# A change to a kernel

A Trainium2 kernel in raw Bass. Each change is traced through the code before it is run; then its result is given, and at the end why.

## The inputs

From the reference program:

~~~python
kernel_name = 'mk_xattn_ffn_d2_seqx_r8_96eee0'
~~~

The reference program's inputs, by name, type and shape:

~~~text
x: float32 [8, 256, 128]
ctx_1024: float32 [8, 256, 128]
itok_BxS_8_8191: int32 [8, 256]
itok_BxS2_1_8191: int32 [8, 256]
mask_BxSxS2_if1: int32 [8, 256, 256]
L0_xattn_wq_w: float32 [128, 128]
L0_xattn_wq_b: float32 [128]
L0_xattn_wk_w: float32 [128, 128]
L0_xattn_wk_b: float32 [128]
L0_xattn_wv_w: float32 [128, 128]
L0_xattn_wv_b: float32 [128]
L0_xattn_wo_w: float32 [128, 128]
L0_xattn_wo_b: float32 [128]
L0_ffn_Wg: float32 [128, 8]
L0_ffn_bg: float32 [8]
L0_ffn_W1: float32 [8, 128, 512]
L0_ffn_b1: float32 [8, 512]
L0_ffn_W2: float32 [8, 512, 128]
L0_ffn_b2: float32 [8, 128]
L1_xattn_W_q: float32 [128, 128]
L1_xattn_W_k: float32 [128, 128]
L1_xattn_W_v: float32 [128, 128]
L1_xattn_W_o: float32 [128, 128]
L1_ffn_W_fc: float32 [512, 128]
L1_ffn_W_proj: float32 [128, 512]
~~~

## The kernel

This version passes the check below. Parts that the changes do not touch are left out, as marked.

~~~python
from contextlib import ExitStack
import numpy as np
import concourse.bass as bass
from concourse import mybir
F32 = mybir.dt.float32
F16 = mybir.dt.float16
BF16 = mybir.dt.bfloat16
I32 = mybir.dt.int32
U32 = mybir.dt.uint32
ALU = mybir.AluOpType
ACT = mybir.ActivationFunctionType
AX = mybir.AxisListType
P = 128
B, S, D, H = 8, 256, 128, 16
DH = D // H
QT = S // P
NT = B * QT
HG = 4
NG = H // HG
NE, HID = 8, 512
# ... lines 21 to 26 stand in the diff
QK = 16.0
SC = QK * QK
MROW = 64.0
# ... lines 30 to 38 left out
def constants():
    eye = np.eye(P, dtype=np.float32)
    before = np.triu(np.ones((P, P), np.float32), 1)
# ... lines 42 to 47 left out
    slope_col = np.tile(slopes.astype(np.float32), B)[:, None]
# ... lines 49 to 57 left out
def layer(index, sem):
    names = ["ctx_loaded", "norm_own", "xvar", "xrstd", "xn_ready", "xnT_done", "xnT_copied",
             "q_done", "q_copied", "k_done", "k_copied", "v_done", "v_copied", "q_hi", "q_lo",
             "k_hi", "k_lo", "k_rep", "q_tile", "p1_done", "max_done", "m_parts", "own",
             "mT_done", "mT_copied", "m_rows", "p2_done", "exp_done", "pv_done", "o_copied", "ot_done",
             "ot_norm", "o_rc", "aT_done", "aT_copied", "op_done", "x_added"]
    ly = {n: sem(f"L{index}_{n}") for n in names}
    ly.update(index=index, bias=index == 0, position=index == 1)
    if ly["position"]:
# ... lines 67 to 71 left out
def build(nc, t, out):
    with ExitStack() as ctx:
        def sb(name, shape, dt=F32):
            return ctx.enter_context(nc.sbuf_tensor(name, shape, dt))
        def psum(name, shape, dt=F32):
            return ctx.enter_context(nc.psum_tensor(name, shape, dt))
        def sem(name):
            return ctx.enter_context(nc.semaphore(name))
        X = sb("X", [P, NT + QT, D])
        eye = sb("eye", [P, P])
        eye16 = sb("eye16", [P, P], F16)
        rows = sb("rows", [P, 3])
        W = {}
        for L in range(2):
            for n in "qkvo":
                W[n, L] = sb(f"w{n}{L}", [P, D])
        qkb = sb("qkb", [P, 3])
        qkbs = sb("qkbs", [P, 2])
        vb = sb("vb", [P, D])
        ob = sb("ob", [P, D])
        ctxT = [sb(f"ctxT{i}", [P, S]) for i in range(2)]
        xn = [sb(f"xn{i}", [P, QT, D]) for i in range(2)]
# ... lines 94 to 96 left out
        rstd = sb("rstd", [P, QT])
        carried_v = sb("carried_v", [P, QT])
        mhalf = sb("mhalf", [P, NT])
        table_warm = sb("table_warm", [P, 1])
        warmed = sem("warmed")
        xnT = sb("xnT", [P, S])
        qf, kf = sb("qf", [P, S]), sb("kf", [P, S])
        q_hi = [sb(f"q_hi{i}", [P, S], F16) for i in range(2)]
        q_lo = [sb(f"q_lo{i}", [P, S], F16) for i in range(2)]
# ... lines 106 to 116 left out
        Pt = [sb(f"Pt{i}", [P, HG, QT * S]) for i in range(NG)]
# ... lines 118 to 120 left out
        attn = sb("attn", [P, QT, D])
# ... lines 122 to 137 left out
        mk = {n: sem(f"mask_{n}") for n in ("raw", "bias", "own", "count", "any")}
        layers = ly = [layer(0, sem), layer(1, sem)]
        loaded, loaded_x, loaded_late, pos_stored = sem("loaded"), sem("loaded_x"), sem("loaded_late"), sem("pos_stored")
        inited, zeroed = sem("inited"), sem("zeroed")
        N_LOADS, N_LOADS_X, N_LATE = 6, 4, 21
        N_PARTS_MADE = 8
        INIT_KEYS, INIT_TILES, INIT_SECOND, N_INIT = 15, 18, 23, 26
        pos_dram = nc.dram_tensor("pos_parts_dram", (B, H, KS, S), F16).ap()
        parts_made = sem("parts_made")
        w_ff = sb("w_ff", [P, W_BLOCKS, P])
        b1c = sb("b1c", [P, HC, NE])
        braw = sb("braw", [P, NE * D // P])
        brest = sb("brest", [P, NE * D // P])
        bparts = sb("bparts", [P, PARTS, NE * D // P], F16)
        b2rows = sb("b2rows", [P, NE * D], F16)
# ... lines 153 to 155 left out
        xn2 = Pt[2][:, :, :].rearrange("p i (t d) -> p (i t) d", d=D)
        before = sb("before", [P, P])
# ... lines 158 to 161 left out
        onehot = sb("onehot", [P, NT, NE])
# ... lines 163 to 165 left out
        gate = sb("gate", [P, NT])
# ... lines 167 to 187 left out
        xn_dram = nc.dram_tensor("normed_x", (NT * P, D), F32).ap()
        ys_dram = nc.dram_tensor("sorted_y", (SLOT_TILES * P, D), F32).ap()
# ... lines 190 to 194 left out
        xt = [sb(f"xt{i}", [P, D]) for i in range(XT_BUFS)]
        x_t = [sb(f"x_t{i}", [P, P]) for i in range(X_BUFS)]
# ... lines 197 to 207 stand in the diff
        wpr = sb("wpr", [P, HC, D])
        hr, h2 = ([Pt[n][:, 2 * i:2 * i + 2, :].rearrange("p a (k n) -> p (a k) n", k=QT) for i in range(2)]
# ... lines 210 to 221 stand in the diff
                slot_fn(s, s % 2, s)
        def keys_ahead(ly, s):
            return s == -2
        def exists(s, d):
            return s is None or 0 <= s + d < B
        def attention_on_tensor(pe, ly, masked, ffn=None):
# ... lines 228 to 244 left out
            def scores(b, i, nxt, cur):
                for hh in range(2):
                    h = 2 * i + hh
                    if nxt:
                        if h == 0:
                            pe.wait_ge(ly["q_tile"], 64 * (b + 2))
                            pe.wait_ge(ly["k_rep"], 48 * (b + 2))
                            if ly["position"]:
# ... lines 253 to 285 left out
            def slot_fn(b, par, s):
                new, nxt, cur, old, older = (exists(s, d) for d in (2, 1, 0, -1, -2))
                par1 = 1 - par
                if s == -1 and ly["bias"]:
                    pe.wait_ge(loaded_x, 16 * N_LOADS_X)
                    pe.matmul(M[1][:, 0:D], vb[:, :], W["o", 0][:, :], start=True, stop=True).then_inc(ly["vb_turned"], 1)
# ... lines 292 to 299 left out
                gate = s == B and ly["bias"]
# ... lines 301 to 318 left out
                if new:
                    pe.wait_ge(ly["xn_ready"], b + 3)
# ... lines 321 to 358 left out
                if cur:
                    if old:
                        pe.wait_ge(ly["x_added"], b)
# ... lines 362 to 382 left out
        def keys_on_scalar(act, ly, b, nxt):
# ... lines 384 to 386 left out
            act.activation(kf[:, :], M[0][:, 0:S], ACT.Identity, bias=qkbs[:, 1:2] if ly["bias"] else 0.0,
                           scale=QK).then_inc(ly["k_copied"], 1)
# ... lines 389 to 392 left out
            if b == -2:
                act.wait_ge(ly["k_hi"], 1)
                if ly["bias"]:
                    act.wait_ge(inited, INIT_TILES)
                for block in (0, 2):
                    act.dma_start(Kt[0][block:P:4, :, :], k_hi[:, :]).then_inc(ly["k_rep"], 16)
        def attention_on_scalar(act, ly, ffn=None):
            def o_copy(b, par):
                act.wait_ge(ly["pv_done"], NG * (b + 1))
                act.activation(Osb[par][:, :, :].rearrange("p t n -> p (t n)"), M[1][:, :], ACT.Identity,
                               bias=rows[:, 2:3] if ly["position"] else 0.0).then_inc(ly["o_copied"], 1)
            def slot_fn(b, par, s):
                new, nxt, cur, old, older = (exists(s, d) for d in (2, 1, 0, -1, -2))
                def exp(i):
# ... lines 407 to 412 left out
                    act.activation(Pt[i // 2][:, 2 * j:2 * j + 2, :].rearrange("p a n -> p (a n)"),
                                   S2[i % 2][:, :, :, :].rearrange("p a k n -> p (a k n)"), ACT.Exp,
                                   scale=1.0 / SC).then_inc(ly["exp_done"], 1)
# ... lines 416 to 435 left out
                gate = s == B and ly["bias"]
# ... lines 437 to 445 left out
                if new:
                    act.wait_ge(ly["q_done"], b + 3)
                    if nxt:
                        act.wait_ge(ly["q_lo"], b + 2)
                    act.activation(qf[:, :], M[0][:, 0:S], ACT.Identity, bias=qkbs[:, 0:1] if ly["bias"] else 0.0,
                                   scale=QK / float(np.sqrt(DH))).then_inc(ly["q_copied"], 1)
# ... lines 452 to 454 left out
                    act.activation(q_hi[par][:, :], qf[:, :], ACT.Copy).then_inc(ly["q_hi"], 1)
                    if s == -2:
                        act.wait_ge(ly["q_hi"], 1)
                        for block in range(2):
                            act.dma_start(Qt[0][block:P:4, :, :], q_hi[par][:, :]).then_inc(ly["q_tile"], 16)
# ... lines 460 to 466 left out
                if nxt:
                    act.wait_ge(ly["v_done"], b + 2)
                    if b == -1:
                        act.wait_ge(inited, N_INIT)
# ... lines 471 to 481 left out
        def norm_stats(v, b, own, var, applied=None):
            norm_sums(v, b, own)
            norm_moments(v, b, own, var, applied)
        def norm_sums(v, b, own):
            for q in range(QT):
                i = v.bn_stats(st6[:, q, :], X[:, b * QT + q, :])
            i.then_inc(own, 1)
        def norm_moments(v, b, own, var, applied):
            v.wait_ge(own, 2 * b + 1)
            carrier_on_vector(v)
            if applied:
                v.wait_ge(*applied)
            for q in range(QT):
                i = v.bn_aggr(mv[:, q, :], st6[:, q, :])
            i.then_inc(own, 1)
            v.wait_ge(own, 2 * b + 2)
            v.tensor_scalar(ve[:, :], mv[:, :, 1], EPS, None, ALU.add).then_inc(var, 1)
        def norm_apply(v, b, dst, rst, done):
            v.wait_ge(rst, b + 1)
            for q in range(QT):
                i = v.tensor_scalar(dst[:, q, :], X[:, b * QT + q, :], mv[:, q, 0:1], rstd[:, q:q + 1],
                                    ALU.subtract, ALU.mult)
            i.then_inc(done, 1)
        def norm_apply_on_gpsimd(pool, ly, b, nxt, par):
            pool.wait_ge(ly["xrstd"], b + 1)
            if nxt:
                pool.wait_ge(ly["xnT_done"], b - 1)
            for q in range(QT):
                i = pool.tensor_scalar(xn[par][:, q, :], X[:, b * QT + q, :], mv[:, q, 0:1], rstd[:, q:q + 1],
                                       ALU.subtract, ALU.mult)
            i.then_inc(ly["xn_ready"], 1)
        def norm_root(pool, b, var, rst):
            pool.wait_ge(var, b + 1)
            pool.tensor_tensor(rstd[:, :], ve[:, :], mhalf[:, 0:QT], ALU.pow).then_inc(rst, 1)
        def first_tiles_on_vector(v):
            v.tensor_scalar(Kt[0][:, :, :], Kt[0][:, :, :], rows[:, 0:1], None, ALU.add).then_inc(inited, 1)
            v.tensor_scalar(q_const[:, :, :], q_const[:, :, :], rows[0:KB, 1:2], None, ALU.add).then_inc(inited, 1)
        def other_tiles_on_vector(v):
            v.tensor_copy(eye16[:, :], eye[:, :]).then_inc(inited, 1)
            v.tensor_copy(eye_bf[:, :], eye[:, :]).then_inc(inited, 1)
            for i in range(1, NBUF):
                v.memset(Kt[i][:, :, :], 0.0).then_inc(inited, 1)
            v.memset(Vt[1][:, :, :, :], 0.0).then_inc(inited, 1)
            v.wait_ge(inited, INIT_SECOND)
            v.memset(Vheads[1][:, :, :, DH], 1.0).then_inc(inited, 1)
            for i in range(1, NBUF):
                v.tensor_scalar(Kt[i][:, :, :], Kt[i][:, :, :], rows[:, 0:1], None, ALU.add).then_inc(inited, 1)
        def attention_on_vector(v, ly, ffn=None):
            def reduce(b, par, h):
# ... lines 531 to 533 left out
                v.tensor_reduce(nm[par][:, h // 8, :, h % HG, h // HG % 2], S1[h % 2][:, :, :], AX.X, ALU.max, negate=True)\
                 .then_inc(ly["max_done"], 1)
            def shift(b, par, half):
# ... lines 537 to 539 left out
                v.tensor_scalar(mparts[par][:, half, :, :, 0, :].rearrange("p q i g -> p (q i) g"),
                                nm[par][:, half, :, :, :].rearrange("p q i g -> p (q i) g"), 1.0 / MROW, None, ALU.mult) \
                 .then_inc(ly["m_parts"], 1)
            def o_norm(b):
# ... lines 544 to 549 left out
                v.tensor_tensor(attn[:, :, :].rearrange("p q (h d) -> p (q h) d", d=DH), ot[:, :, 0:DH],
                                rc[:, :, :].rearrange("p q h -> p (q h)").unsqueeze(2).to_broadcast([P, QT * H, DH]),
                                ALU.mult).then_inc(ly["ot_norm"], 1)
            def applied(b):
                if b:
                    return ly["xn_ready"], b
                return (layers[0]["xn_ready"], B) if ly["position"] else None
            def slot_fn(b, par, s):
                nxt, cur, old = (exists(s, d) for d in (1, 0, -1))
                ahead = s is None or s <= 5
                def r(i):
                    if nxt:
                        reduce(b + 1, 1 - par, 2 * i)
                        reduce(b + 1, 1 - par, 2 * i + 1)
                if cur and ly["bias"]:
                    shift(b, par, 1)
# ... lines 566 to 578 stand in the diff
                if s == -1 and ly["bias"]:
                    v.wait_ge(ly["vb_turned"], 1)
                    v.tensor_tensor(ob[:, :], ob[:, :], M[1][:, 0:D], ALU.add).then_inc(ly["ob_made"], 1)
                r(1)
                if s == B and ly["bias"]:
                    v.wait_ge(ly["pv_done"], NG * B - 1)
                    gate_norms(v, 0, GATE_AHEAD)
                r(2)
                if s == -2 and ly["bias"]:
# ... lines 588 to 591 left out
                if nxt and ly["bias"]:
                    shift(b + 1, 1 - par, 0)
                r(4)
                if old:
                    v.wait_ge(ly["op_done"], b)
                    if ly["bias"]:
# ... lines 598 to 607 stand in the diff
                    gate_stats(v, 0, GATE_AHEAD * QT)
                    gate_variances(v, 0, GATE_AHEAD * QT)
                r(5)
                if ahead and cur:
                    norm_moments(v, b + 3, ly["norm_own"], ly["xvar"], applied(b + 3))
                if ffn and s == B - 1:
# ... lines 614 to 617 left out
        def key_rests_on_gpsimd(pool, ly, b, nxt):
            if nxt:
                pool.wait_ge(ly["k_rep"], 48 * (b + 2))
            pool.wait_ge(ly["k_hi"], b + 3)
            pool.tensor_tensor(k_lo[:, :], kf[:, :], k_hi[:, :], ALU.subtract).then_inc(ly["k_lo"], 1)
        def attention_on_gpsimd(pool, ly):
            def parts(b, par, half):
# ... lines 625 to 631 left out
                pool.tensor_scalar(rest, own, 1.0 / MROW, 0.0, ALU.mult, ALU.add).then_inc(ly["own"], 1)
# ... lines 633 to 635 left out
                pool.tensor_tensor(rest, rest, part[0], ALU.subtract).then_inc(ly["own"], 1)
                pool.wait_ge(ly["own"], base + 3)
                pool.tensor_copy(part[1], rest).then_inc(ly["own"], 1)
                pool.wait_ge(ly["own"], base + 4)
# ... lines 640 to 669 stand in the diff
                if nxt and ly["bias"]:
                    pool.wait_ge(ly["ob_made"], 1)
                    pool.tensor_tensor(X[:, (b + 1) * QT:(b + 2) * QT, :], X[:, (b + 1) * QT:(b + 2) * QT, :],
# ... lines 673 to 678 stand in the diff
                    biases_on_gpsimd(pool)
                if s == 4 and ly["bias"]:
                    positions_on_gpsimd(pool)
            slots_loop(pool, slot_and_small_parts)
        def load_weights(sp, n):
            sp.dma_start(w_ff[:, W_CHUNK * n:W_CHUNK * n + W_CHUNK, :], t["w"][:, W_CHUNK * n:W_CHUNK * n + W_CHUNK, :]) \
# ... lines 685 to 687 left out
        def keys_on_sync(sp, ly, b, nxt):
            sp.wait_ge(ly["k_hi"], b + 3)
            if nxt:
# ... lines 691 to 699 left out
            if ly["position"]:
                if nxt:
# ... lines 702 to 706 left out
        def attention_on_sync(sp, ly, late):
# ... lines 708 to 712 left out
            def slot_fn(b, par, s):
                new, nxt, cur = (exists(s, d) for d in (2, 1, 0))
                if new and cur:
                    sp.wait_ge(ly["v_done"], b + 1)
                    sp.wait_ge(ly["k_done"], b + 1)
                if s == -1 and ly["bias"]:
                    sp.wait_ge(inited, N_INIT)
                if new and not keys_ahead(ly, s):
                    context_on_sync(sp, ly, b, par)
                if cur:
                    rows_of_maximum(b, 1)
                    if ly["bias"]:
                        load_weights(sp, b)
                if new:
                    if nxt:
# ... lines 728 to 732 left out
                    if s > -2:
                        sp.wait_ge(ly["q_hi"], b + 3)
                        for block in range(2):
                            sp.dma_start(tile[block:P:4, :, :], q_hi[par][:, :]).then_inc(ly["q_tile"], 16)
                    sp.wait_ge(ly["q_lo"], b + 3)
                    sp.dma_start(tile[2:P:4, :, :], q_lo[par][:, :]).then_inc(ly["q_tile"], 16)
                    if not keys_ahead(ly, s):
                        keys_on_sync(sp, ly, b, nxt)
                if nxt:
                    rows_of_maximum(b + 1, 0)
                if s in (-1, 0, 1):
                    for dst, src in late[s + 1::3]:
# ... lines 745 to 750 stand in the diff
                ii = v.bn_stats(st_all[:, i, :], X[:, i, :])
            ii.then_inc(moe["norm_own"], 1)
        def gate_variances(v, start, end):
            n = 2 if start else 0
            v.wait_ge(moe["norm_own"], n + 1)
            for i in range(start, end):
                ii = v.bn_aggr(mv_all[:, i, :], st_all[:, i, :])
            ii.then_inc(moe["norm_own"], 1)
            v.wait_ge(moe["norm_own"], n + 2)
            v.tensor_scalar(ve_all[:, start:end], mv_all[:, start:end, 1], EPS, None, ALU.add).then_inc(moe["var"], 1)
        def gate_norms(v, start, end):
            v.wait_ge(moe["rstd"], 2 if start else 1)
            for b in range(start, end):
                for i in range(b * QT, b * QT + QT):
                    ii = v.tensor_scalar(xn2[:, i, :], X[:, i, :], mv_all[:, i, 0:1], rstd_all[:, i:i + 1],
                                         ALU.subtract, ALU.mult)
                ii.then_inc(moe["xn"], 1)
        def gate_on_vector(v):
            gate_stats(v, GATE_AHEAD * QT, NT)
            gate_variances(v, GATE_AHEAD * QT, NT)
            gate_norms(v, GATE_AHEAD, B)
            v.wait_ge(loaded_late, 16 * N_LATE)
            v.wait_ge(moe["gm"], B)
            v.tensor_tensor(logit[:, :, :], S1[0][:, 0, 0:NT * NE].rearrange("p (t e) -> p t e", e=NE),
                            bg[:, :].unsqueeze(1).to_broadcast([P, NT, NE]), ALU.add).then_inc(moe["logit"], 1)
        def gate_on_gpsimd(pool):
            for n, ts in enumerate((slice(0, GATE_AHEAD * QT), slice(GATE_AHEAD * QT, NT))):
                pool.wait_ge(moe["var"], n + 1)
                pool.tensor_tensor(rstd_all[:, ts], ve_all[:, ts], mhalf[:, ts], ALU.pow).then_inc(moe["rstd"], 1)
        def gate_bank(b):
            return S2[b % 2][:, 0, :, 0:P]
        def gate_products(pe, start, end):
            if start == 0:
                pe.wait_ge(loaded_late, 16 * N_LATE)
                pe.wait_ge(ly[0]["max_done"], H * B)
            for b in range(start, end):
                if b < B:
                    pe.wait_ge(moe["xn"], b + 1)
# ... lines 789 to 792 left out
                    mm.then_inc(moe["xT"], 1)
# ... lines 794 to 801 left out
        def gate_on_tensor(pe):
            gate_products(pe, GATE_AHEAD, B + 1)
            pe.wait_ge(moe["onehot"], 1)
            oh = onehot[:, :, :].rearrange("p t e -> p (t e)")
            pe.matmul(M[0][:, 0:P], before[:, :], oh, start=True, stop=True).then_inc(moe["ranks"], 1)
            pe.matmul(M[1][:, 0:P], ones32[:, :], oh, start=True, stop=True).then_inc(moe["ranks"], 1)
# ... lines 808 to 813 left out
        def gate_copies(act, start, end):
            for b in range(start, end):
                act.wait_ge(moe["xT"], b + 1)
# ... lines 817 to 820 left out
        def gate_on_scalar(act):
            gate_copies(act, GATE_AHEAD, B)
            act.wait_ge(moe["r"], 5)
            act.activation(t2[:, :, :].rearrange("p t e -> p (t e)"), t1[:, :, :].rearrange("p t e -> p (t e)"),
                           ACT.Exp).then_inc(moe["exp"], 1)
        def route_on_vector(v):
            count = [0]
            def step(ins):
                ins.then_inc(moe["r"], 1)
                count[0] += 1
                v.wait_ge(moe["r"], count[0])
# ... lines 832 to 838 left out
            v.tensor_tensor(onehot[:, :, :], num, first[:, :].unsqueeze(2).to_broadcast(te), ALU.is_equal).then_inc(moe["onehot"], 1)
            step(v.tensor_tensor(t1[:, :, :], logit[:, :, :], top[:, :].unsqueeze(2).to_broadcast(te), ALU.subtract))
            v.wait_ge(moe["ranks"], 2)
# ... lines 842 to 855 left out
            v.tensor_copy(slot[:, :], slotf[:, :]).then_inc(moe["slots"], 1)
            v.wait_ge(moe["slots"], 1)
# ... lines 858 to 863 left out
            v.tensor_tensor(token_at[:, :, :], is_tile_of[:, :, :], route_c[:, 3, 0:NT].unsqueeze(2).to_broadcast(ij),
                            ALU.mult).then_inc(moe["tokens_known"], 1)
# ... lines 866 to 875 left out
            v.tensor_scalar(expert[:, :], expf[:, :], float(NE - 1), None, ALU.min).then_inc(moe["slots"], 1)
            v.wait_ge(moe["exp"], 1)
            step(v.tensor_reduce(gsum[:, :], t2[:, :, :], AX.X, ALU.add))
            v.reciprocal(gate[:, :], gsum[:, :]).then_inc(moe["gate"], 1)
        def biases_on_gpsimd(pool):
            pool.wait_ge(loaded_late, 16 * N_LATE)
            pool.memset(b2rows[:, :], 0.0).then_inc(moe["bsplit"], 1)
            pool.tensor_scalar(brest[:, :], braw[:, :], WS, 0.0, ALU.mult, ALU.add).then_inc(moe["bsplit"], 1)
# ... lines 884 to 886 left out
            pool.tensor_tensor(brest[:, :], brest[:, :], bparts[:, 0, :], ALU.subtract).then_inc(parts_made, 1)
# ... lines 888 to 890 left out
            pool.tensor_tensor(bparts[:, 2, :], brest[:, :], bparts[:, 1, :], ALU.subtract).then_inc(moe["bsplit"], 1)
        def positions_on_gpsimd(pool):
            pool.tensor_copy(pos_f[:, :], pos_i[:, :]).then_inc(parts_made, 1)
            pool.wait_ge(parts_made, 3)
            pool.tensor_scalar(pos_r[:, :], pos_f[:, :], slope[:, 0:1], SC / MROW, ALU.mult, ALU.mult).then_inc(parts_made, 1)
# ... lines 896 to 898 left out
            pool.tensor_tensor(pos_r[:, :], pos_r[:, :], pos_parts[:, PARTS, :], ALU.subtract).then_inc(parts_made, 1)
# ... lines 900 to 902 left out
            pool.tensor_tensor(pos_parts[:, PARTS + 2, :], pos_r[:, :], pos_parts[:, PARTS + 1, :], ALU.subtract).then_inc(parts_made, 1)
# ... lines 904 to 911 left out
        def mask_on_vector(v, i):
            if i:
                v.wait_ge(mk["bias"], i)
                v.tensor_reduce(mask_min[:, i - 1:i], mask_bias[:, i - 1, :], AX.X, ALU.min).then_inc(mk["own"], 1)
            if i % 2 == 0:
                v.wait_ge(mk["raw"], 16 * (i // 2 + 1))
            v.tensor_scalar(mask_bias[:, i, :], mask_raw(i // 8)[:, i % 8 * S:i % 8 * S + S], 0.0, MASKED,
                            ALU.is_equal, ALU.mult).then_inc(mk["bias"], 1)
        def mask_count_on_vector(v):
            v.wait_ge(mk["bias"], NT)
            v.tensor_reduce(mask_min[:, NT - 1:NT], mask_bias[:, NT - 1, :], AX.X, ALU.min).then_inc(mk["own"], 1)
            v.wait_ge(mk["own"], NT)
            v.tensor_reduce(mask_least[:, :], mask_min[:, :], AX.X, ALU.min).then_inc(mk["own"], 1)
            v.wait_ge(mk["own"], NT + 1)
            v.tensor_scalar(mask_hit[:, :], mask_least[:, :], 0.0, None, ALU.is_lt).then_inc(mk["own"], 1)
            v.wait_ge(mk["count"], 1)
            v.tensor_scalar(mask_any[:, :], S2[0][:, 0, 0, 0:1], 1.0, None, ALU.min).then_inc(mk["any"], 1)
        def mask_on_tensor(pe):
            pe.wait_ge(mk["own"], NT + 2)
            pe.wait_ge(moe["hf"], SLOT_TILES)
            pe.matmul(S2[0][:, 0, 0, 0:1], ones32[:, :], mask_hit[:, :], start=True, stop=True).then_inc(mk["count"], 1)
        def inputs_on_gpsimd(pool, start, end):
            for j in range(start, end):
                if j >= XT_BUFS:
                    pool.wait_ge(moe["tT"], j - XT_BUFS + 1)
                pool.indirect_dma_start(xt[j % XT_BUFS][:, :], None, xn_dram,
                                        bass.IndirectOffsetOnAxis(ap=source[:, j:j + 1].bitcast(U32), axis=0)) \
                    .then_inc(moe["xt"][j % XT_BUFS], 16)
        def gather(pool, start, end):
# ... lines 941 to 947 stand in the diff
            inputs_on_gpsimd(pool, 0, XT_BUFS)
            key_rests_on_gpsimd(pool, ly[1], -2, False)
            inputs_on_gpsimd(pool, XT_BUFS, SLOT_TILES)
# ... lines 951 to 957 stand in the diff
            for s in range(-3, SLOT_TILES + 2):
                slot_fn(s)
        def reused(b):
            return not isinstance(b, int) or b >= 2
        def normed_on_sync(sp, start, end):
            sp.wait_ge(moe["xn"], end)
            rows_out = xn_dram.rearrange("(i p) d -> p i d", p=P)
            sp.dma_start(rows_out[:, start * QT:end * QT, :], xn2[:, start * QT:end * QT, :]).then_inc(moe["xn_stored"], 16)
        def experts_on_sync(sp):
            context_on_sync(sp, ly[1], -2, 0)
            def store(j):
                sp.wait_ge(moe["ysb"], j + 1)
                sp.dma_start(ys_dram.rearrange("(j p) d -> j p d", p=P)[j, :, :], ysb[j % Y_BUFS][:, :]) \
# ... lines 971 to 978 left out
        def experts_on_tensor(pe):
            pe.wait_ge(moe["slots"], 2)
            pe.wait_ge(moe["weights"], 16 * B)
            pe.wait_ge(moe["brows"], 16 * PARTS)
            first_keys_on_tensor(pe, ly[1])
            def second_weights(e, c):
                w = w_ff[:, NE * HC:, :].rearrange("p (e c) n -> p e (c n)", e=NE)
# ... lines 986 to 991 left out
            def first(j):
                pe.wait_ge(moe["w1"], j + 1)
                pe.wait_ge(moe["xc"], j + 1)
                if j >= H_BUFS:
                    pe.wait_ge(moe["hf"], j - H_BUFS + 1)
# ... lines 997 to 1000 left out
            def turn(j):
# ... lines 1002 to 1004 left out
                if j >= 2:
                    pe.wait_ge(moe["xc"], j - 1)
                pe.transpose(M[j % 2][:, 0:P], xt[j % XT_BUFS][:, :], eye[:, :]).then_inc(moe["tT"], 1)
            def second(j, e):
                pe.wait_ge(moe["hf"], j + 1)
                if j >= 2:
                    pe.wait_ge(moe["ysb"], j - 1)
# ... lines 1012 to 1014 left out
                pe.matmul(o, ones16[:, :], b2rows[:, bass.ds(e * D, D)], start=False, stop=True).then_inc(moe["y"], 1)
# ... lines 1016 to 1027 left out
        def experts_on_scalar(act):
            keys_on_scalar(act, ly[1], -2, False)
            act.wait_ge(moe["slots"], 2)
            for j in range(SLOT_TILES):
# ... lines 1032 to 1035 left out
                for c in range(HC):
                    i = act.activation(hf[j % HF_BUFS][:, c * P:(c + 1) * P],
                                       S2[j % H_BUFS // 2][:, j % 2, c // 2, (c % 2) * P:(c % 2 + 1) * P],
                                       ACT.Silu, bias=b1c[:, c, bass.ds(e, 1)])
                i.then_inc(moe["hf"], 1)
        def experts_on_vector(v):
            def w1_of(e):
                w = w_ff[:, 0:NE * HC, :].rearrange("p (e c) n -> p e (c n)", e=NE)
                return w[:, bass.ds(e, 1), :].rearrange("p e n -> p (e n)")
            v.wait_ge(moe["slots"], 2)
            v.wait_ge(moe["weights"], 16 * B)
            def slot_fn(s):
                if is_tile(s + 3):
# ... lines 1049 to 1052 left out
                    v.tensor_copy(w1_t[j % X_BUFS][:, :, :].rearrange("p c n -> p (c n)"),
                                  w1_of(e)).then_inc(moe["w1"], 1)
                    v.wait_ge(moe["tT"], j + 1)
                    v.tensor_copy(x_t[j % X_BUFS][:, :], M[j % 2][:, 0:P]).then_inc(moe["xc"], 1)
                if is_tile(s - 1):
# ... lines 1058 to 1061 left out
                    v.tensor_copy(ysb[j % Y_BUFS][:, :], S1[j % 2][:, 0, 0:D]).then_inc(moe["ysb"], 1)
                if 0 <= s - 3 < NT:
                    mask_on_vector(v, s - 3)
# ... lines 1065 to 1077 stand in the diff
            for s in range(-1, 2):
                slot_fn(s, s % 2, s)
            with eng.Fori(1, 2) as i:
                for par in range(2):
                    slot_fn(2 * i + par, par, None)
# ... lines 1083 to 1097 stand in the diff
                    elif not isinstance(b, int) or b >= 1:
                        v.wait_ge(ff["mem"], base)
                    v.scalar_tensor_tensor(tmp[:, :], mem[par][:, k - 1, :], BETA, mem[par][:, 0, :], ALU.mult, ALU.add) \
                        .then_inc(ff["mem"], 1)
# ... lines 1102 to 1109 stand in the diff
                    v.wait_ge(ff[f"stored{par}"], 8 * (b - par))
                v.scalar_tensor_tensor(fin[par][:, :, :].rearrange("p q d -> p (q d)"), S1[1][:, 0, :], 1.0 / STEPS,
                                       X[:, bass.ds(QT * b, QT), :].rearrange("p q d -> p (q d)"),
# ... lines 1113 to 1133 stand in the diff
                        pe.wait_ge(ff["relu"], b + 1)
                    for c in range(HC):
                        mm = pe.matmul(S2[par][:, c // 2, c % 2, :], wfc[:, c * P:(c + 1) * P], gT[par][:, :],
                                       start=True, stop=True)
                    mm.then_inc(ff["h"], 1)
                if exists(s, 3):
                    pe.wait_ge(ff["xn"], b + 4)
                    if s != -3:
                        pe.wait_ge(ff["xTc"], b + 3)
                    for q in range(QT):
                        mm = pe.transpose(S1[0][:, q, 0:P], xn[1 - par][:, q, :], eye[:, :])
# ... lines 1145 to 1150 stand in the diff
                        for c in range(HC):
                            mm = pe.matmul(M[1 - par][:, q * D:(q + 1) * D], h2[1 - par][:, c, q * P:(q + 1) * P], wpr[:, c, :],
# ... lines 1153 to 1159 stand in the diff
                        mm = pe.matmul(S1[1][:, 0, :], eye16[:, :], spike[1 - par][:, k, :], start=(k == 0),
                                       stop=(k == STEPS - 1))
                    mm.then_inc(ff["count"], 1)
# ... lines 1163 to 1174 stand in the diff
                    act.activation(flat, S2[par][:, :, :, :].rearrange("p a k n -> p (a k n)"), ACT.Relu) \
                       .then_inc(ff["relu"], 1)
                    act.wait_ge(ff["relu"], b + 3)
                    if reused(b + 2):
                        act.wait_ge(ff["y"], b + 1)
                    act.activation(h2[par].rearrange("p c n -> p (c n)"), flat, ACT.Square).then_inc(ff["sq"], 1)
                if exists(s, 3):
                    act.wait_ge(ff["xT"], b + 4)
                    if reused(b + 3):
                        act.wait_ge(ff["h"], b + 2)
                    act.activation(gT[1 - par][:, :].rearrange("p (q n) -> p q n", q=QT), S1[0][:, :, 0:P], ACT.Copy) \
                       .then_inc(ff["xTc"], 1)
# ... lines 1187 to 1199 stand in the diff
                sp.wait_ge(ff["out"], b + 1)
                sp.dma_start(out[b, :, :].rearrange("(q p) d -> p q d", p=P), fin[b % 2][:, :, :]) \
                  .then_inc(ff[f"stored{b % 2}"], 16)
            for par in range(2):
                sp.wait_ge(ff[f"stored{par}"], 16 * (B // 2))
        @block.sync
        def _(sp):
            first = QT * 2
            context_on_sync(sp, ly[0], -2, 0)
            for dst, src in [(W["k", 0][:, :], t["wk0"]), (X[:, 0:first, :], t["x"][:, 0:first, :]), (W["q", 0][:, :], t["wq0"])]:
                sp.dma_start(dst, src).then_inc(loaded, 16)
            for dst, src in [(X[:, first:NT, :], t["x"][:, first:NT, :]), (W["v", 0][:, :], t["wv0"]),
# ... lines 1212 to 1217 left out
            late += [(pos_i[b * H:(b + 1) * H, :], t["pos"][b:b + 1, :].partition_broadcast(H)) for b in range(B)]
            assert len(late) == N_LATE
            sp.wait_ge(inited, INIT_TILES)
# ... lines 1221 to 1228 left out
            normed_on_sync(sp, GATE_AHEAD, B)
# ... lines 1230 to 1243 left out
        def _(act):
# ... lines 1245 to 1248 left out
            act.wait_ge(inited, 1)
            act.activation(table_warm[:, :], mhalf[:, 0:1], ACT.Exp).then_inc(warmed, 1)
            act.wait_ge(inited, INIT_KEYS)
# ... lines 1252 to 1256 left out
            attention_on_scalar(act, ly[1], ffn)
            ffn_loop(act, ffn)
# ... lines 1259 to 1265 stand in the diff
            v.memset(Kt[0][:, :, :], 0.0).then_inc(inited, 1)
            v.memset(q_const[:, :, :], 0.0).then_inc(inited, 1)
            for i in range(2):
                v.memset(mparts[i][:, :, :, :, :, :], 0.0).then_inc(inited, 1)
            v.memset(Vt[0][:, :, :, :], 0.0).then_inc(inited, 1)
            v.wait_ge(inited, 10)
            for i in range(2):
                v.memset(mparts[i][:, :, :, :, PARTS:2 * PARTS, :].rearrange("p a q i k g -> p (a q i) (k g)"), MROW).then_inc(inited, 1)
            v.memset(Vheads[0][:, :, :, DH], 1.0).then_inc(inited, 1)
            v.wait_ge(loaded, 16 * N_LOADS)
            v.tensor_scalar(qkbs[:, 0:1], qkb[:, 0:1], QK / float(np.sqrt(DH)), None, ALU.mult).then_inc(inited, 1)
            v.tensor_scalar(qkbs[:, 1:2], qkb[:, 1:2], QK, None, ALU.mult).then_inc(inited, 1)
            v.tensor_scalar(vb[:, :], ones32[:, :], qkb[:, 2:3], None, ALU.mult).then_inc(inited, 1)
# ... lines 1279 to 1339 left out
~~~

## The check

Each version is built for the chip and then run in the instruction-level simulator with its race detector on. The run must end, and the outputs must be finite and agree with the reference within bounds. A version can fail by a data race, a semaphore race, a deadlock, NaN or inf, wrong values, a read of memory that it has not written, or a refusal by the build. The simulator fills memory that was never written with NaN and refuses most reads of bytes that still belong to an earlier tile.

## Change 1, to the kernel above

~~~diff
--- before.py
+++ after.py
@@ -21,6 +21,7 @@
 HC = HID // P
 EPS = 1e-5
 STEPS, BETA = 5, 0.9
+SPIKE = 1.75 * 2.0 ** 30
 W_BLOCKS = 2 * NE * HC
 W_CHUNK = W_BLOCKS // B
 SLOT_TILES = NT + NE - 1
@@ -197,11 +198,11 @@
         w1_t = [sb(f"w1_t{i}", [P, HC, P]) for i in range(X_BUFS)]
         hf = [sb(f"hf{i}", [P, HID]) for i in range(HF_BUFS)]
         ysb = [sb(f"ysb{i}", [P, D]) for i in range(Y_BUFS)]
-        yg = Pt[3][:, :, :].rearrange("p i (t d) -> p (i t) d", d=D)
+        yg = w_ff[:, 0:NT, :]
         moe = {n: sem(f"moe_{n}") for n in (
             "weights", "bsplit", "brows", "xn_stored", "rows_known", "tokens_known", "sourced", "source",
             "norm_own", "var", "rstd", "xn", "xT", "xTc", "gm", "logit",
-            "r", "exp", "gate", "onehot", "ranks", "slots", "tT", "xc", "w1", "h", "hf", "y", "ysb", "gathered0", "gathered1", "gathered", "x")}
+            "r", "exp", "gate", "onehot", "ranks", "slots", "tT", "xc", "w1", "h", "hf", "y", "ysb", "gathered0", "gathered1", "gathered2", "gathered3", "gathered", "x", "scaled", "mixed")}
         moe["xt"] = [sem(f"moe_xt{i}") for i in range(XT_BUFS)]
         moe["stored"] = [sem(f"moe_stored{i}") for i in range(Y_BUFS)]
         wfc = sb("wfc", [P, HID])
@@ -210,12 +211,11 @@
                   for n in range(2))
         mem = [Pt[2 + i][:, :, :].rearrange("p i (k n) -> p (i k) n", n=S) for i in range(2)]
         spike = [sb(f"spike{i}", [P, STEPS, S], F16) for i in range(2)]
-        above = sb("above", [P, STEPS, S])
-        minus_one = sb("minus_one", [P, 1])
+        spike_bias = sb("spike_bias", [P, 1])
         tmp = sb("tmp", [P, S])
         fin = [sb(f"fin{i}", [P, QT, D]) for i in range(2)]
         ff = {n: sem(f"ff_{n}") for n in ("norm_own", "var", "rstd", "xn", "xT", "xTc", "h", "relu", "sq", "y",
-                                          "yc", "mem", "above", "spike", "count", "out", "stored0", "stored1")}
+                                          "yc", "mem", "spike", "count", "out", "stored0", "stored1")}
         block = ctx.enter_context(nc.Block())
         def slots_loop(eng, slot_fn):
             for s in range(-3, B + 1):
@@ -566,13 +566,25 @@
                 r(0)
                 if s == -1 and ly["bias"]:
                     v.wait_ge(loaded_x, 16 * N_LOADS_X)
-                gathering = ly["position"] and s == -1
-                if s == -2 and ly["position"]:
-                    v.wait_ge(moe["gathered1"], 16 * QT)
-                    add_experts(v, QT, 2 * QT)
-                if ahead and cur:
+                if ly["position"] and s < 0:
+                    if s == -1:
+                        add_experts(v, 2)
+                    if s != -2:
+                        norm_sums(v, b + 3, ly["norm_own"])
+                    norm_moments(v, b + 3, ly["norm_own"], ly["xvar"], applied(b + 3))
+                    if s == -3:
+                        add_experts(v, 1)
+                        norm_sums(v, 1, ly["norm_own"])
+                    if s < -1:
+                        norm_apply(v, b + 3, xn[1 - par], ly["xrstd"], ly["xn_ready"])
+                    if s == -2:
+                        v.wait_ge(ly["q_hi"], 1)
+                        v.tensor_tensor(q_lo[par][:, :], qf[:, :], q_hi[par][:, :], ALU.subtract).then_inc(ly["q_lo"], 1)
+                elif ahead and cur:
+                    if ly["position"] and b + 3 >= MIX:
+                        v.wait_ge(moe["mixed"], b + 3 - MIX + 1)
                     norm_sums(v, b + 3, ly["norm_own"])
-                elif ahead and not gathering:
+                elif ahead:
                     norm_stats(v, b + 3, ly["norm_own"], ly["xvar"], applied(b + 3))
                 if s == -3 and ly["bias"]:
                     first_tiles_on_vector(v)
@@ -598,10 +610,8 @@
                         v.wait_ge(ly["x_biased"], b)
                     x = X[:, (b - 1) * QT:b * QT, :].rearrange("p q d -> p (q d)")
                     v.tensor_tensor(x, M[1][:, 0:S], x, ALU.add).then_inc(ly["x_added"], 1)
-                if gathering:
-                    v.wait_ge(moe["gathered"], 16 * (NT - 2 * QT))
-                    add_experts(v, 2 * QT, NT)
-                    norm_stats(v, b + 3, ly["norm_own"], ly["xvar"], applied(b + 3))
+                if ly["position"] and s == -1:
+                    add_experts(v, 3)
                 if ffn and s == B - 1:
                     ffn_start(ffn, -3)
                 if s == B - 1 and ly["bias"]:
@@ -640,30 +650,29 @@
                 pool.tensor_tensor(part[2], rest, part[1], ALU.subtract).then_inc(ly["m_parts"], 1)
             def slot_fn(b, par, s):
                 new, nxt, cur = (exists(s, d) for d in (2, 1, 0))
-                gathering = ly["position"] and s == -1
                 if cur and ly["position"]:
                     parts(b, par, 1)
-                if s < 0 and not gathering:
+                if s < 0 and ly["position"]:
+                    norm_root(pool, b + 3, ly["xvar"], ly["xrstd"])
+                    if s == -3:
+                        gather(pool, 2 * QT + 1, 2 * QT + 2)
+                    if s == -2:
+                        gather(pool, 2 * QT + 2, 2 * QT + 8)
+                elif s < 0:
                     norm_root(pool, b + 3, ly["xvar"], ly["xrstd"])
                     norm_apply_on_gpsimd(pool, ly, b + 3, nxt, 1 - par)
-                if s == -3 and ly["position"]:
-                    gather(pool, 2 * QT, 2 * QT + 3)
-                elif s == -3:
+                if s == -3 and ly["bias"]:
                     key_rests_on_gpsimd(pool, ly, -2, False)
                 if new:
                     if cur:
                         pool.wait_ge(ly["q_tile"], 64 * (b + 1))
-                    pool.wait_ge(ly["q_hi"], b + 3)
-                    pool.tensor_tensor(q_lo[par][:, :], qf[:, :], q_hi[par][:, :], ALU.subtract).then_inc(ly["q_lo"], 1)
+                    if s > -2 or ly["bias"]:
+                        pool.wait_ge(ly["q_hi"], b + 3)
+                        pool.tensor_tensor(q_lo[par][:, :], qf[:, :], q_hi[par][:, :], ALU.subtract).then_inc(ly["q_lo"], 1)
                     if cur and ly["position"]:
                         parts(b + 1, 1 - par, 0)
                     if not keys_ahead(ly, s):
                         key_rests_on_gpsimd(pool, ly, b, nxt)
-                    elif ly["position"]:
-                        gather(pool, 2 * QT + 3, NT)
-                    if gathering:
-                        norm_root(pool, b + 3, ly["xvar"], ly["xrstd"])
-                        norm_apply_on_gpsimd(pool, ly, b + 3, nxt, 1 - par)
                 if 0 <= s <= 5:
                     norm_root(pool, b + 3, ly["xvar"], ly["xrstd"])
                     norm_apply_on_gpsimd(pool, ly, b + 3, nxt, 1 - par)
@@ -673,6 +682,11 @@
                                        ob[:, :].unsqueeze(1).to_broadcast([P, QT, D]), ALU.add).then_inc(ly["x_biased"], 1)
                 if nxt and ly["position"] and not (new and cur):
                     parts(b + 1, 1 - par, 0)
+                if ly["position"] and s == -1:
+                    norm_apply_on_gpsimd(pool, ly, b + 3, nxt, 1 - par)
+                    gather(pool, 2 * QT + 8, NT)
+                if ly["position"] and 0 <= s < B - MIX:
+                    mix_on_gpsimd(pool, b + MIX)
             def slot_and_small_parts(b, par, s):
                 slot_fn(b, par, s)
                 if s == 3 and ly["bias"]:
@@ -745,6 +759,7 @@
                         sp.dma_start(dst, src).then_inc(loaded_late, 16)
             slots_loop(sp, slot_fn)
         GATE_AHEAD = B - 2
+        MIX = 4
         def gate_stats(v, start, end):
             v.wait_ge(ly[0]["x_added"], end // QT)
             for i in range(start, end):
@@ -941,7 +956,7 @@
             for i in range(start, end):
                 pool.indirect_dma_start(yg[:, i, :], None, ys_dram,
                                         bass.IndirectOffsetOnAxis(ap=slot[:, i:i + 1].bitcast(U32), axis=0)) \
-                    .then_inc(moe[f"gathered{i // QT}" if i < 2 * QT else "gathered"], 16)
+                    .then_inc(moe[f"gathered{i // QT}" if i < MIX * QT else "gathered"], 16)
         def gather_on_gpsimd(pool):
             pool.wait_ge(moe["source"], 1)
             pool.wait_ge(moe["xn_stored"], 16 * 2)
@@ -951,7 +966,7 @@
             pool.wait_ge(moe["slots"], 1)
             for i in range(Y_BUFS):
                 pool.wait_ge(moe["stored"][i], 16 * len(range(i, SLOT_TILES, Y_BUFS)))
-            gather(pool, 0, 2 * QT)
+            gather(pool, 0, 2 * QT + 1)
         def is_tile(j):
             return 0 <= j < SLOT_TILES
         def tiles_loop(slot_fn):
@@ -1065,13 +1080,22 @@
             tiles_loop(slot_fn)
             mask_count_on_vector(v)
             v.wait_ge(moe["gate"], 1)
-            v.wait_ge(moe["gathered0"], 16 * QT)
-            add_experts(v, 0, QT)
-        def add_experts(v, start, end):
-            for i in range(start, end):
+            add_experts(v, 0)
+        def add_experts(v, b):
+            v.wait_ge(moe[f"gathered{b}"], 16 * QT)
+            for i in range(b * QT, b * QT + QT):
                 ii = v.scalar_tensor_tensor(X[:, i, :], yg[:, i, :], gate[:, i:i + 1], X[:, i, :], ALU.mult, ALU.add)
             ii.then_inc(moe["x"], 1)
-            v.wait_ge(moe["x"], 1 if start == 0 else 2 if start == QT else 3)
+            v.wait_ge(moe["x"], b + 1)
+        def mix_on_gpsimd(pool, b):
+            ys = yg[:, b * QT:b * QT + QT, :]
+            if b == MIX:
+                pool.wait_ge(moe["gate"], 1)
+                pool.wait_ge(moe["gathered"], 16 * (NT - MIX * QT))
+            pool.tensor_tensor(ys, ys, gate[:, b * QT:b * QT + QT].unsqueeze(2).to_broadcast([P, QT, D]), ALU.mult) \
+                .then_inc(moe["scaled"], 1)
+            pool.wait_ge(moe["scaled"], b - MIX + 1)
+            pool.tensor_tensor(X[:, b * QT:b * QT + QT, :], X[:, b * QT:b * QT + QT, :], ys, ALU.add).then_inc(moe["mixed"], 1)
         def ffn_start(slot_fn, s):
             slot_fn(s, s % 2, s)
         def ffn_loop(eng, slot_fn):
@@ -1083,15 +1107,11 @@
             for s in range(4, 10):
                 slot_fn(s, s % 2, s)
         def ffn_on_vector(v):
-            def apply(b, par):
-                if reused(b):
-                    v.wait_ge(ff["xT"], b - 1)
-                norm_apply(v, b, xn[par], ff["rstd"], ff["xn"])
-            def membrane(b, par, new):
+            def membrane(b, par):
                 base = 2 * (STEPS - 1) * b
                 v.wait_ge(ff["yc"], b + 1)
                 if reused(b):
-                    v.wait_ge(ff["above"], b - 1)
+                    v.wait_ge(ff["spike"], b - 1)
                 for k in range(1, STEPS):
                     if k > 1:
                         v.wait_ge(ff["mem"], base + 2 * k - 2)
@@ -1102,8 +1122,6 @@
                     v.wait_ge(ff["mem"], base + 2 * k - 1)
                     v.scalar_tensor_tensor(mem[par][:, k, :], mem[par][:, k - 1, :], 1.0, tmp[:, :], ALU.is_gt, ALU.subtract,
                                            reverse1=True).then_inc(ff["mem"], 1)
-                    if k == 2 and new:
-                        apply(b + 3, 1 - par)
             def result(b, par):
                 v.wait_ge(ff["count"], b + 1)
                 if reused(b):
@@ -1113,21 +1131,20 @@
                                        ALU.mult, ALU.add).then_inc(ff["out"], 1)
             def slot_fn(b, par, s):
                 if exists(s, 3):
-                    norm_stats(v, b + 3, ff["norm_own"], ff["var"], (ly[1]["xn_ready"], B) if s == -3 else None)
-                    if not exists(s, 0):
-                        apply(b + 3, 1 - par)
+                    norm_stats(v, b + 3, ff["norm_own"], ff["var"], (ly[1]["xn_ready"], B) if s == -3 else (ff["xn"], b + 3))
                 if exists(s, 0):
-                    membrane(b, par, exists(s, 3))
+                    membrane(b, par)
                 if exists(s, -2):
                     result(b - 2, par)
             return slot_fn
         def ffn_on_gpsimd(pool):
             for b in range(B):
                 norm_root(pool, b, ff["var"], ff["rstd"])
+                if b >= 2:
+                    pool.wait_ge(ff["xT"], b - 1)
+                norm_apply(pool, b, xn[b % 2], ff["rstd"], ff["xn"])
         def ffn_on_tensor(pe):
             def slot_fn(b, par, s):
-                if s == -1:
-                    pe.wait_ge(ly[1]["x_added"], B)
                 if exists(s, 2):
                     pe.wait_ge(ff["xTc"], b + 3)
                     if reused(b + 2):
@@ -1145,6 +1162,8 @@
                     mm.then_inc(ff["xT"], 1)
                 if exists(s, 1):
                     pe.wait_ge(ff["sq"], b + 2)
+                    if s == -1:
+                        pe.wait_ge(ly[1]["x_added"], B)
                     if reused(b + 1):
                         pe.wait_ge(ff["yc"], b)
                     for q in range(QT):
@@ -1153,7 +1172,7 @@
                                            start=(c == 0), stop=(c == HC - 1))
                     mm.then_inc(ff["y"], 1)
                 if exists(s, -1):
-                    pe.wait_ge(ff["spike"], b)
+                    pe.wait_ge(ff["spike"], b + 1 if s == B else b)
                     if not (isinstance(b, int) and b == 1):
                         pe.wait_ge(ff["out"], b - 1)
                     for k in range(STEPS):
@@ -1163,12 +1182,16 @@
             return slot_fn
         def ffn_on_scalar(act):
             def slot_fn(b, par, s):
+                if s == -1:
+                    act.activation(table_warm[:, :], spike_bias[:, :], ACT.Sigmoid).then_inc(warmed, 1)
                 if exists(s, -1):
-                    act.wait_ge(ff["mem"], 2 * (STEPS - 1) * b)
-                    if not (isinstance(b, int) and b == 1):
-                        act.wait_ge(ff["spike"], b - 1)
-                    act.activation(above[:, :, :], mem[1 - par][:, 0:STEPS, :], ACT.Relu, bias=minus_one[:, :]) \
-                       .then_inc(ff["above"], 1)
+                    if reused(b - 1):
+                        act.wait_ge(ff["count"], b - 2)
+                    cuts = (0, STEPS - 1, STEPS) if s == B else (0, STEPS)
+                    for start, end in zip(cuts, cuts[1:]):
+                        act.wait_ge(ff["mem"], 2 * (STEPS - 1) * (b - 1) + 2 * (end - 1))
+                        act.activation(spike[1 - par][:, start:end, :], mem[1 - par][:, start:end, :], ACT.Sigmoid,
+                                       bias=spike_bias[:, :], scale=SPIKE).then_inc(ff["spike"], 1)
                 if exists(s, 2):
                     flat = hr[par].rearrange("p c n -> p (c n)")
                     act.wait_ge(ff["h"], b + 3)
@@ -1187,13 +1210,8 @@
                 if exists(s, 1):
                     act.wait_ge(ff["y"], b + 2)
                     if reused(b + 1):
-                        act.wait_ge(ff["above"], b)
+                        act.wait_ge(ff["spike"], b)
                     act.activation(mem[1 - par][:, 0, :], M[1 - par][:, 0:S], ACT.Copy).then_inc(ff["yc"], 1)
-                if exists(s, -1):
-                    act.wait_ge(ff["above"], b)
-                    if reused(b - 1):
-                        act.wait_ge(ff["count"], b - 2)
-                    act.activation(spike[1 - par][:, :, :], above[:, :, :], ACT.Sign).then_inc(ff["spike"], 1)
             return slot_fn
         def ffn_on_sync(sp):
             for b in range(B):
@@ -1259,7 +1277,7 @@
         @block.vector
         def _(v):
             v.memset(mhalf[:, :], -0.5).then_inc(inited, 1)
-            v.memset(minus_one[:, :], -1.0).then_inc(inited, 1)
+            v.memset(spike_bias[:, :], -(SPIKE + 128.0)).then_inc(inited, 1)
             v.memset(ones32[:, :], 1.0).then_inc(inited, 1)
             v.memset(ones16[:, :], 1.0 / WS).then_inc(inited, 1)
             v.memset(X[:, NT:NT + QT, :], 0.0).then_inc(inited, 1)
~~~

### Trace

1. The hunks in order.
- Constants: `SPIKE` = 1.75 * 2^30.
- `yg` moves from `Pt[3]` to `w_ff[:, 0:NT, :]`. Semaphores `gathered2`, `gathered3`, `scaled`, `mixed` are new.
- `above`, `minus_one` and `ff["above"]` go; `spike_bias` comes.
- Attention on vector: slots s < 0 of layer 1 are rewritten, with `add_experts`, `norm_apply` and `q_lo` on vector; later slots gain a wait on `mixed`.
- Attention on gpsimd: roots stay, gathers are split anew, q_lo and apply are skipped in the first slots, and `mix_on_gpsimd` is added.
- `MIX = 4`; the semaphore choice and range of the gathers change.
- `add_experts` takes a batch index; `mix_on_gpsimd` is defined.
- FFN: apply moves to gpsimd, `above` is removed, one Sigmoid makes the spikes, and the `x_added` and `spike` waits shift.
- Init memset of `spike_bias`.

2. Space and aliasing of `yg`. `w_ff` is [128, 64, 128] and `yg` is its blocks 0..15. Their last reader is the vector copy through `w1_of`. Gathers start after `stored` is complete for every tile, and the printed waits run from `ysb` back through `hf` to `w1`, so those reads are done. The loads of `w_ff` finished before (`weights`, 16 * B). No overlap.

3. Do the gathers cover 0..15 with matching counts? `gather(pool, 0, 2 * QT + 1)` does 0..4, slot -3 does 5, slot -2 does 6..11, slot -1 does 12..15. `gathered0` to `gathered3` each get 2 * 16 = 32, and `add_experts` waits 16 * QT = 32. `gathered` gets 8 * 16 = 128, and the mix waits 16 * (16 - 8) = 128. Consistent.

4. Vector in layer 1, slot -3 (par 1). `norm_sums(0)` makes `norm_own` 1. Moments wait for 1, make 2, wait for 2, then `xvar` 1. `add_experts(1)` waits `gathered1` (tiles 2, 3, already issued) and `x` >= 2. `norm_sums(1)` makes `norm_own` 3 and reuses `st6` after the awaited aggregation. `norm_apply` waits `xrstd` >= 1, which the pool gives on `xvar` 1, and writes `xn[0]`.

5. Slot -2 (par 0). `norm_sums` is skipped, and moments(1) wait `norm_own` >= 3 and `xn_ready` >= 1, so `mv` is free. Apply writes `xn[1]`. The new q_lo waits `q_hi` >= 1 and writes `q_lo[0]`. The scalar engine overwrites `qf` in slot -1 only after `q_lo` >= b + 2 = 1. The pool skips its own q_lo there by `if s > -2 or ly["bias"]`, so each value is made once.

6. Slot -1. `add_experts(2)` waits `gathered2` (tile 5 was issued in slot -3) and `x` >= 3, then sums(2) and moments(2) follow. The pool does root(2), q_lo, key rests, parts(0), then apply(2) into `xn[0]` with `xnT_done` >= 1. Could parts(0) block apply in a circle? The parts need maxima of batch 0, which the vector engine reduces in the same slot with no need of `xn_ready` 3. No circle. `add_experts(3)` needs tiles 6 and 7, gathered in pool slot -2.

7. How far does the new wait go?
`if ly["position"] and b + 3 >= MIX: v.wait_ge(moe["mixed"], b + 3 - MIX + 1)`.
It stands in the branch `elif ahead and cur`, with `ahead = s is None or s <= 5`. The loop is `for s in range(-3, B + 1)` with b = s.
- s = 0: b + 3 = 3, no wait.
- s = 1: batch 4, waits 1.
- s = 2: batch 5, waits 2.
- s = 3: batch 6, waits 3.
- s = 4: batch 7, waits 4.
- s = 5: batch 8, waits 8 - 4 + 1 = 5. `cur` holds, since 5 < 8, and `ahead` holds.

8. How many increments does `mixed` get? The only one is at the end of `mix_on_gpsimd`, called under `0 <= s < B - MIX`, which is s = 0, 1, 2, 3 for batches 4, 5, 6, 7. The total is 4. The semaphore is new in this change, and left-out lines are outside the changed hunks, so they hold no further increment.

9. Is slot 5 really executed with batch 8? The passing code normalises a dummy batch there: `X = sb("X", [P, NT + QT, D])` with `v.memset(X[:, NT:NT + QT, :], 0.0)` gives tiles 16 and 17 exactly for it, and the pool runs `if 0 <= s <= 5: norm_root(...)` as the partner. Nothing guards b + 3 < B in the new wait. The vector queue therefore stops at value 5 while `mixed` stays at 4.

10. Can anything release it? No. The pool meets `norm_root(pool, 8, ...)` in slot 5 and waits `xvar` >= 9, which needs the blocked vector engine. Even a pool running on would issue no further mix. The remaining reduces and `x_added` of layer 1 are behind the blocked wait, so the tensor and scalar engines starve, and the FFN start on vector at slot 7 is never reached.

11. Does a race come earlier, in slots 0 to 4? The mix of batch 4 scales `yg` in place, waits `scaled` >= 1, then adds into X tiles 8 and 9. Vector reads them after `mixed` 1. Vector's residual add into X batch 4 comes in slot 5. Gate is covered by `moe["gate"]`. Pool increments of `xn_ready` and `q_lo` follow vector's through `xvar` and `q_hi`. No race appears.

12. The FFN arithmetic, for completeness. The ulp at SPIKE is 128, so SPIKE + 128 is exact. A membrane of 1 + 2^-23 gives 224 - 128 = 96, Sigmoid 1; a membrane of 1 gives -128, which is 0 in fp16. Single or double rounding agree. `spike_bias` is written by the second memset, and the scalar engine has passed `INIT_KEYS`. The split with `cuts` at s = B gives `spike` 8 then 9, matching `b + 1 if s == B`. This code would be sound but lies beyond the stop.

13. Weighing. The one fault is certain on every schedule: a static wait for 5 on a semaphore with 4 increments, in layer 1 slot 5. Nothing earlier is found. The forecast is a hang of the vector engine at that wait, with the other engines waiting behind it.

Verdict before the run: it deadlocks (chance of passing: 4 in 100).

### Result

The version deadlocked.

~~~text
DeadlockException: Deadlock detected!
simulate(): machine quiescent with 14 timeline(s) still parked — deadlock:
  The program has branches, so an instruction said to be still to come may never run.
  Core 0: DVE is stuck at I-4428 (BNStats, kernel.py:487): moe_mixed (Sem227) is 4 and must be >= 5. Everything found on this core that adds to it has run; PL I-1001 (TensorTensor, kernel.py:1098) is the last in program order.
  Core 0: ACT is stuck at I-2696 (Activation, kernel.py:413): L1_p2_done (Sem172) is 42 and must be >= 43. PE I-10288 (Matmult, kernel.py:238) wo
~~~

## Trying a fix

Steps 7 to 9 found it: DVE, stuck at BNStats I-4428, needs `moe_mixed` >= 5 for dummy batch 8, while PL's last TensorTensor, I-1001, left it at 4. The wait must cover only mixed batches, 4 to 7; a fifth mix would index past `gate`.

~~~diff
--- before.py
+++ after.py
@@ -582,5 +582,5 @@
                         v.tensor_tensor(q_lo[par][:, :], qf[:, :], q_hi[par][:, :], ALU.subtract).then_inc(ly["q_lo"], 1)
                 elif ahead and cur:
-                    if ly["position"] and b + 3 >= MIX:
+                    if ly["position"] and MIX <= b + 3 < B:
                         v.wait_ge(moe["mixed"], b + 3 - MIX + 1)
                     norm_sums(v, b + 3, ly["norm_own"])
~~~

Slots 1 to 4 still wait for mixes 1 to 4, the full supply. Slot 5 then reads only the zeroed tiles 16 and 17, which no mix writes, so nothing goes unordered. The remaining risk lies past the old stop: the feed-forward part with its Sigmoid spikes, the moved apply and the later `x_added` wait has not run yet. Its printed counts match, so a pass is likely. Chance of passing: 85 in 100.

The patched version passed the check.

The run confirms that, with batch 8 outside the wait, layer 1 and the feed-forward part end with accepted outputs; the patched version was not run on a chip. This cures the fault and gives up no ordering, since no mix writes tiles 16 and 17. It keeps the dummy normalisation; ending it would mean mending `s <= 5` on vector and `0 <= s <= 5` on pool together. No hunk was tested alone.

## Why change 1 failed

The rule comes from the code's arithmetic: a wait for more than the total of increments never passes. Before the change the dummy batch was safe because its tiles were memset and its normalisation awaited no count of mixed batches. A chip would hang too (not run); the Trainium skill's page on debugging hangs lists unsatisfiable semaphore waits as a cause.

The trace in hindsight. The forecast of a deadlock was right, and steps 7 to 9 decided it. Step 2 claims more than is printed: the waits that would link `ysb` to `y` and `hf` to `h` stand in left-out lines. Step 8 leaned on left-out lines holding no further increment, which the message settles. Step 10 is right that nothing releases the wait, but it most likely names the wrong stop for pool. In slot 5 pool meets `parts(b + 1, 1 - par, 0)` for batch 6 before `norm_root`. That half needs the maxima of heads 0 to 7, and vector reduces only heads 0 and 1, in `r(0)`, before its blocked wait. Pool should therefore be parked in `parts` or before it. The wait of `parts` on the maxima stands in a left-out line, and the printed part of the message does not show where pool is parked. The stop shows that vector got through the early slots of steps 4 to 6, but it proves neither their values nor the FFN arithmetic in step 12; the passing run of the patched version agrees with both, without testing either by itself.

To carry over. When a change adds a counted wait inside a loop that runs ahead of its data, put the last slot that enters the branch into the formula, dummy batches included, and compare the result with the total of increments.
